# A change to a kernel

A Trainium2 kernel in raw Bass. Each change is traced through the code before it is run; then its result is given, and at the end why.

## The inputs

From the reference program:

~~~python
kernel_name = 'mk_dlrm_tower_d1_rec_r8_6a60c3'
~~~

The reference program's inputs, by name, type and shape:

~~~text
dense_ctx: float32 [512, 16]
ids: int32 [512, 39]
tbl_0: float32 [125000, 16]
tbl_1: float32 [1000, 16]
tbl_2: float32 [1000, 16]
tbl_3: float32 [1250, 16]
tbl_4: float32 [1250, 16]
tbl_5: float32 [1000, 16]
tbl_6: float32 [125000, 16]
tbl_7: float32 [125000, 16]
tbl_8: float32 [1250, 16]
tbl_9: float32 [1250, 16]
tbl_10: float32 [12500, 16]
tbl_11: float32 [1000, 16]
tbl_12: float32 [12500, 16]
tbl_13: float32 [125000, 16]
tbl_14: float32 [1250, 16]
tbl_15: float32 [1250, 16]
tbl_16: float32 [1000, 16]
tbl_17: float32 [1250, 16]
tbl_18: float32 [125000, 16]
tbl_19: float32 [1000, 16]
tbl_20: float32 [1000, 16]
tbl_21: float32 [1000, 16]
tbl_22: float32 [12500, 16]
tbl_23: float32 [1250, 16]
tbl_24: float32 [1250, 16]
tbl_25: float32 [1250, 16]
tbl_26: float32 [125000, 16]
tbl_27: float32 [1250, 16]
tbl_28: float32 [1000, 16]
tbl_29: float32 [125000, 16]
tbl_30: float32 [125000, 16]
tbl_31: float32 [12500, 16]
tbl_32: float32 [12500, 16]
tbl_33: float32 [1250, 16]
tbl_34: float32 [125000, 16]
tbl_35: float32 [1250, 16]
tbl_36: float32 [1000, 16]
tbl_37: float32 [1000, 16]
tbl_38: float32 [12500, 16]
W_top1: float32 [400, 512]
b_top1: float32 [512]
W_top2: float32 [512, 256]
b_top2: float32 [256]
W_top3: float32 [256, 1]
L0_rec_f0: float32 [1521, 128]
L0_rec_f1: float32 [4992, 128]
L0_rec_f2: float32 [4992, 128]
~~~

## The kernel

This version passes the check below.

~~~python
import numpy as np
import concourse.bass as bass
from concourse import mybir
from contextlib import ExitStack
B, F, D, M = 512, 39, 16, 128
P = 128
BLOCKS = B // P
TB = P // D
CHUNKS = 4
TILES = 4
CPOS = TILES * P
CB = TILES * TB
LO = 64
KX = LO + F
SH = 3
NT = 7
NSHIFT = (F + 1) // 2
PR = SH * F
FG = 4
NG = 10
ZF = TB * F
ZC = ZF + TB
PAD = 2 * TB
H1, H2 = 512, 256
DC = 16
def fields(g):
    return range(FG * g, min(FG * (g + 1), F))
ACT_GROUPS = [g for g in range(NG) if g % 2 == 0]
DVE_GROUPS = [g for g in range(NG) if g % 2 == 1]
NA, ND = len(ACT_GROUPS), len(DVE_GROUPS)
DVE_FIELDS = sum(len(fields(g)) for g in DVE_GROUPS)
SLOTS = TILES * NG
T_SLOT = {2: 0, 4: 1, 6: 2, 8: 3}
X0T_SLOT = 12
REP_SLOT = 13
ROLL_SLOT = {14 + 2 * t: t for t in range(NT)}
L0_SLOT = {19 + 2 * t: t for t in range(NT)}
X1_SLOT = 33
def program(nc, ids, tables, w0a, w0b, w1, w2, wt1, bt1, wt2, bt2, wt3, ctx_t, sel_d, selt_d, ident_d, mask_d, out):
    f32 = mybir.dt.float32
    f32r = mybir.dt.float32r
    i32 = mybir.dt.int32
    ALU = mybir.AluOpType
    ACT = mybir.ActivationFunctionType
    AX = mybir.AxisListType
    stack = ExitStack()
    with stack:
        def sb(name, shape, dt=f32):
            return stack.enter_context(nc.sbuf_tensor(name, shape, dt))
        def pb(name):
            return stack.enter_context(nc.psum_tensor(name, [P, 512], f32))
        def sem(name):
            return stack.enter_context(nc.semaphore(name))
        w1h = sb("w1h", [P, F, M], f32r)
        w1l = sb("w1l", [P, F, M], f32r)
        w2s = sb("w2s", [P, F, M])
        z_all = sb("z_all", [P, F, PAD + B])
        w1raw = z_all[:, :, :].rearrange("p f b -> p (f b)")[:, 0:F * M]
        w0braw = z_all[0:PR, :, :].rearrange("p f b -> p (f b)")[:, F * M:F * M + NT * M]
        selraw = z_all[0:KX, :, :].rearrange("p f b -> p (f b)")[:, 7000:7000 + (NT + 1) * PR]
        seltraw = z_all[0:KX, :, :].rearrange("p f b -> p (f b)")[:, 8000:8000 + F + 1]
        w0s = sb("w0s", [PR, NT, M])
        x1h = sb("x1h", [P, 2, CPOS], f32r)
        x1l = sb("x1l", [P, 2, CPOS], f32r)
        xs = sb("xs", [P, P, D], f32r)
        sel = sb("sel", [KX, NT + 1, PR], f32r)
        selt = sb("selt", [KX, F + 1], f32r)
        ident = sb("ident", [P, P])
        mask = sb("mask", [P, TB])
        bdiag = sb("bdiag", [P, TILES, ZC])
        x0t = sb("x0t", [P, 2, TILES, F + 1])
        cur1 = sb("cur1", [P, TILES, M])
        acc = sb("acc", [P, 2, M])
        fold = sb("fold", [P, 2, FG * M])
        psum_a = sb("psum_a", [P, 2, M])
        out0 = sb("out0", [P, B])
        out1 = sb("out1", [P, PAD + B])
        idx = sb("idx", [P, F], i32)
        b1c = sb("b1c", [P, H1 // P])
        b2c = sb("b2c", [P, H2 // P])
        w3c = sb("w3c", [P, H2 // P])
        ctx_sb = sb("ctx_sb", [DC, B])
        yrow = sb("yrow", [1, B])
        arena = sb("arena", [P, 22528 // 4])
        prod = arena[:, 0:2560].rearrange("p (s f m) -> p s f m", s=5, f=FG)
        rep = arena[0:PR, 2560:3072]
        z = arena[0:PR, 3072:4608].rearrange("p (s n) -> p s n", s=3)
        emb = arena[:, 4608:4608 + F * D].rearrange("p (f d) -> p f d", d=D)
        wt1_sb = arena[:, 0:2048].rearrange("p (k n) -> p k n", k=4)
        wt2_sb = arena[:, 2048:3072].rearrange("p (k n) -> p k n", k=4)
        h1 = arena[:, 3072:5120].rearrange("p (k n) -> p k n", k=4)
        out2 = arena[:, 5120:5632]
        h2 = fold
        ya = [pb("ya0"), pb("ya1")]
        yd = [pb("yd0"), pb("yd1")]
        roll = [pb("roll0"), pb("roll1")]
        c0 = pb("c0")
        misc = pb("misc")
        idx_in = sem("idx_in")
        const_in = sem("const_in")
        w1_in = sem("w1_in")
        late_in = sem("late_in")
        mlp_in = sem("mlp_in")
        emb_in = sem("emb_in")
        out_done = sem("out_done")
        pads_zero = sem("pads_zero")
        startup = sem("startup")
        sel_ready = sem("sel_ready")
        w0_ready = sem("w0_ready")
        w1h_ready = sem("w1h_ready")
        w1l_ready = sem("w1l_ready")
        emb_used = sem("emb_used")
        t_start = sem("t_start")
        misc_full = sem("misc_full")
        misc_free = sem("misc_free")
        xs_hi = sem("xs_hi")
        xs_ready = sem("xs_ready")
        x0t_ready = sem("x0t_ready")
        rep_full = sem("rep_full")
        rep_ready = sem("rep_ready")
        roll_full = sem("roll_full")
        z_ready = sem("z_ready")
        l0_done = sem("l0_done")
        x1_hi = sem("x1_hi")
        x1_ready = sem("x1_ready")
        ya_full = sem("ya_full")
        ya_free = sem("ya_free")
        yd_full = sem("yd_full")
        yd_free = sem("yd_free")
        prod_ready = sem("prod_ready")
        prod_free = sem("prod_free")
        acc_step = sem("acc_step")
        fold_step = sem("fold_step")
        asum_ready = sem("asum_ready")
        bdiag_ready = sem("bdiag_ready")
        cur1_ready = sem("cur1_ready")
        z_in = sem("z_in")
        o2_full = sem("o2_full")
        o2_ready = sem("o2_ready")
        h1_full = sem("h1_full")
        h1_ready = sem("h1_ready")
        h2_full = sem("h2_full")
        h2_ready = sem("h2_ready")
        y_full = sem("y_full")
        y_ready = sem("y_ready")
        block = stack.enter_context(nc.Block())
        def misc_base(bt, k):
            return bt * (5 * CHUNKS + 4) + 5 + 5 * k
        def misc_use(bt, k, what, n=0):
            extra = 4 if k == CHUNKS - 1 else 0
            at = {"t": 1 + n, "x0t": 2 + extra, "z": (0, 1 + extra, 3 + extra, 4 + extra)[n]}[what]
            return misc_base(bt, k) + at
        def z_use(bt, k, q, last):
            if last and k == CHUNKS - 1:
                return misc_base(bt, k) + q
            return misc_use(bt, k, "z", q)
        FLUSH = 5 + (BLOCKS - 1) * (5 * CHUNKS + 4) + 5 * (CHUNKS - 1) + TILES
        @block.sync
        def _(sp):
            sp.dma_start(idx[:], ids[0:P, :]).then_inc(idx_in, 16)
            sp.dma_start(selraw, sel_d).then_inc(const_in, 16)
            sp.dma_start(seltraw, selt_d).then_inc(const_in, 16)
            sp.dma_start(ident[:], ident_d).then_inc(const_in, 16)
            sp.dma_start(mask[:], mask_d).then_inc(const_in, 16)
            sp.dma_start(w0s[:].rearrange("p t m -> p (t m)"), w0a).then_inc(const_in, 16)
            sp.dma_start(w0braw, w0b).then_inc(const_in, 16)
            sp.dma_start(w1raw.rearrange("p (f m) -> p f m", m=M), w1.rearrange("(f g) m -> g f m", g=M)).then_inc(w1_in, 16)
            sp.dma_start(w2s[:], w2.rearrange("(f g) m -> g f m", g=M)).then_inc(late_in, 16)
            sp.dma_start(b1c[:], bt1).then_inc(late_in, 16)
            sp.dma_start(b2c[:], bt2).then_inc(late_in, 16)
            sp.dma_start(w3c[:], wt3).then_inc(late_in, 16)
            sp.dma_start(ctx_sb[:], ctx_t).then_inc(late_in, 16)
            with sp.Fori(0, BLOCKS - 1) as bt:
                sp.wait_ge(emb_in, bt * (16 * F) + 16 * F)
                sp.dma_start(idx[:], ids[bass.ds(bt * P + P, P), :]).then_inc(idx_in, 16)
            sp.wait_ge(cur1_ready, BLOCKS * 16 + 2)
            sp.wait_ge(x1_ready, BLOCKS * CHUNKS)
            sp.dma_start(wt1_sb[:, 0:3, :], wt1[0:3 * P, :].rearrange("(k p) n -> p k n", p=P)).then_inc(mlp_in, 16)
            sp.dma_start(wt1_sb[0:DC, 3, :], wt1[3 * P:3 * P + DC, :]).then_inc(mlp_in, 16)
            sp.dma_start(wt2_sb, wt2.rearrange("(k p) n -> p k n", p=P)).then_inc(mlp_in, 16)
            sp.wait_ge(y_ready, 1)
            sp.dma_start(out.rearrange("b o -> o b"), yrow[:]).then_inc(out_done, 16)
            sp.wait_ge(out_done, 16)
        @block.gpsimd
        def _(pool):
            def gather(f):
                nc.gpsimd.indirect_dma_start(emb[:, f, :], None, tables[f],
                                             bass.IndirectOffsetOnAxis(ap=idx[:, f:f + 1], axis=0)).then_inc(emb_in, 16)
            nc.gpsimd.memset(xs[32:LO, :, :].bitcast(f32), 0.0).then_inc(pads_zero, 1)
            pool.wait_ge(idx_in, 16)
            for f in range(F):
                gather(f)
            def tile_sum(tau, q, extra):
                s = q % 2
                steps = NA + 1
                for j in range(1, NA):
                    pool.wait_ge(prod_ready, tau * NA + j + 1)
                    if j == 1:
                        last = nc.gpsimd.tensor_tensor(fold[:, s, :], prod[:, 0, :, :].rearrange("p f m -> p (f m)"),
                                                       prod[:, 1, :, :].rearrange("p f m -> p (f m)"), ALU.add)
                        last.then_inc(fold_step, 1)
                    else:
                        pool.wait_ge(fold_step, tau * steps + j - 1)
                        last = nc.gpsimd.tensor_tensor(fold[:, s, :], fold[:, s, :],
                                                       prod[:, j, :, :].rearrange("p f m -> p (f m)"), ALU.add)
                        last.then_inc(fold_step, 1)
                    extra()
                pool.wait_ge(fold_step, tau * steps + NA - 1)
                pool.sem_inc(prod_free, NA)
                nc.gpsimd.tensor_tensor(fold[:, s, 0:2 * M], fold[:, s, 0:2 * M], fold[:, s, 2 * M:4 * M],
                                        ALU.add).then_inc(fold_step, 1)
                pool.wait_ge(fold_step, tau * steps + NA)
                pool.wait_ge(cur1_ready, tau + 1)
                nc.gpsimd.tensor_tensor(psum_a[:, s, :], fold[:, s, 0:M], fold[:, s, M:2 * M], ALU.add)\
                    .then_inc(asum_ready, 1)
                pool.sem_inc(fold_step, 1)
            def block_body(bt, last):
                queue = [] if last else list(range(F))
                every = 0
                def extra():
                    if queue:
                        gather(queue.pop(0))
                if not last:
                    pool.wait_ge(idx_in, bt * 16 + 32)
                    pool.wait_ge(emb_used, bt + 1)
                for t in range(CHUNKS * TILES):
                    tile_sum(bt * 16 + t, t % TILES, extra)
            with pool.Fori(0, BLOCKS - 1) as bt:
                block_body(bt, False)
            block_body(BLOCKS - 1, True)
        @block.scalar
        def _(act):
            act.sem_inc(ya_free, 2)
            act.sem_inc(misc_free, 1)
            act.wait_ge(const_in, 16 * 6)
            nc.scalar.activation(sel[:].rearrange("p t r -> p (t r)"), selraw, ACT.Copy).then_inc(sel_ready, 1)
            nc.scalar.activation(selt[:], seltraw, ACT.Copy).then_inc(sel_ready, 1)
            act.wait_ge(w1_in, 16)
            nc.scalar.activation(w1h[:].rearrange("p f m -> p (f m)"), w1raw, ACT.Copy).then_inc(w1h_ready, 1)
            def t_hi(n, use, j):
                act.wait_ge(misc_full, use + 1)
                act.wait_ge(pads_zero, 1)
                nc.scalar.activation(xs[0:F, :, 4 * j:4 * j + 4], misc[0:F, :].rearrange("p (d b) -> p b d", d=4), ACT.Copy)\
                    .then_inc(xs_hi, 1)
            def x0t_out(c, par, use, first=False):
                act.wait_ge(misc_full, use + 1)
                if not first:
                    act.wait_ge(yd_free, (c - 1) * (TILES * ND) + 2)
                nc.scalar.activation(x0t[:, par, :, :].rearrange("p q f -> p (q f)"), misc[:, 0:TILES * (F + 1)],
                                     ACT.Copy).then_inc(x0t_ready, 1)
                act.wait_ge(x0t_ready, c + 1)
                act.sem_inc(misc_free, 1)
            def rep_out(c):
                act.wait_ge(rep_full, c + 1)
                act.wait_ge(z_ready, c * NT)
                nc.scalar.activation(rep, roll[0][0:PR, :], ACT.Copy).then_inc(rep_ready, 1)
            def x1_hi_out(c, par):
                act.wait_ge(l0_done, c * NT + NT)
                nc.scalar.activation(x1h[:, par, :], c0[:], ACT.Copy).then_inc(x1_hi, 1)
            def z_out(col, use, cnt):
                act.wait_ge(misc_full, use + 1)
                nc.scalar.activation(z_all[:, :, bass.ds(col, TB)].rearrange("p f b -> p b f"),
                                     misc[:, 0:ZF].rearrange("p (b f) -> p b f", f=F), ACT.Copy).then_inc(z_in, 1)
                nc.scalar.activation(out1[:, bass.ds(col, TB)], misc[:, ZF:ZC], ACT.Copy).then_inc(z_in, 1)
                act.wait_ge(z_in, cnt)
                act.sem_inc(misc_free, 1)
            def products(tau, k, q, j):
                g = ACT_GROUPS[j]
                n = tau * NA + j
                bank = ya[(q * NA + j) % 2]
                act.wait_ge(ya_full, n + 1)
                act.wait_ge(prod_free, n + 1)
                for i, f in enumerate(fields(g)):
                    last = nc.scalar.activation(prod[:, j, i, :], bank[:, i * M:(i + 1) * M], ACT.Copy,
                                                scale=x0t[:, k % 2, q, f:f + 1])
                last.then_inc(prod_ready, 1)
                act.wait_ge(prod_ready, n + 1)
                act.sem_inc(ya_free, 1)
            for j in range(4):
                t_hi(j, j, j)
            x0t_out(0, 0, 4, first=True)
            rep_out(0)
            x1_hi_out(0, 0)
            def block_body(bt, last):
                for k in range(CHUNKS):
                    ahead = not (last and k == CHUNKS - 1)
                    c = bt * CHUNKS + k
                    par = (k + 1) % 2
                    for n in range(SLOTS):
                        q, g = divmod(n, NG)
                        tau = bt * 16 + (k * TILES + q)
                        if g == 1:
                            z_out(bt * P + (k * TILES + q) * TB, z_use(bt, k, q, last), tau * 2 + 2)
                        if ahead and k == CHUNKS - 1 and n - 1 in T_SLOT:
                            j = T_SLOT[n - 1]
                            t_hi(0, misc_use(bt, k, "t", j), j)
                        if ahead and n == X0T_SLOT + 1:
                            x0t_out(c + 1, par, misc_use(bt, k, "x0t"))
                        if ahead and n == REP_SLOT + 1:
                            rep_out(c + 1)
                        if ahead and n == X1_SLOT:
                            x1_hi_out(c + 1, par)
                        if g in ACT_GROUPS:
                            products(tau, k, q, ACT_GROUPS.index(g))
            with act.Fori(0, BLOCKS - 1) as bt:
                block_body(bt, False)
            block_body(BLOCKS - 1, True)
            for i in range(2):
                z_out(B + i * TB, FLUSH + i, 2 * (BLOCKS * 16 + 1 + i))
            act.wait_ge(late_in, 16 * 5)
            for i in range(H1 // P):
                act.wait_ge(h1_full, i + 1)
                nc.scalar.activation(h1[:, i, :], [ya[0], yd[0], ya[1], yd[1]][i][:], ACT.Relu, bias=b1c[:, i:i + 1])\
                    .then_inc(h1_ready, 1)
            for i in range(H2 // P):
                act.wait_ge(h2_full, i + 1)
                nc.scalar.activation(h2[:, i, :], roll[i][:], ACT.Relu, bias=b2c[:, i:i + 1]).then_inc(h2_ready, 1)
        @block.vector
        def _(dve):
            nc.vector.memset(cur1[:, 2:4, :], 0.0).then_inc(startup, 1)
            nc.vector.memset(acc[:, 1, :], 0.0).then_inc(startup, 1)
            nc.vector.memset(psum_a[:, 1, :], 0.0).then_inc(startup, 1)
            nc.vector.memset(bdiag[:, 2:4, :], 0.0).then_inc(startup, 1)
            dve.wait_ge(startup, 4)
            dve.sem_inc(cur1_ready, 1)
            dve.sem_inc(asum_ready, 1)
            dve.sem_inc(bdiag_ready, 2)
            dve.sem_inc(yd_free, 2)
            dve.sem_inc(prod_free, NA)
            dve.wait_ge(const_in, 16 * 6)
            for q in range(TILES):
                nc.vector.tensor_copy(bdiag[:, q, ZF:ZC], mask[:]).then_inc(startup, 1)
            nc.vector.tensor_tensor(w0s[:].rearrange("p t m -> p (t m)"), w0s[:].rearrange("p t m -> p (t m)"), w0braw,
                                    ALU.add).then_inc(w0_ready, 1)
            dve.wait_ge(w1h_ready, 1)
            nc.vector.tensor_tensor(w1l[:].rearrange("p f m -> p (f m)"), w1raw,
                                    w1h[:].rearrange("p f m -> p (f m)").bitcast(f32), ALU.subtract).then_inc(w1l_ready, 1)
            def t_lo(n, j):
                dve.wait_ge(xs_hi, n)
                nc.vector.tensor_tensor(xs[LO:KX, :, 4 * j:4 * j + 4], misc[0:F, :].rearrange("p (d b) -> p b d", d=4),
                                        xs[0:F, :, 4 * j:4 * j + 4].bitcast(f32), ALU.subtract).then_inc(xs_ready, 1)
                dve.wait_ge(xs_ready, n)
                dve.sem_inc(misc_free, 1)
            def pair_products(c, t):
                dve.wait_ge(rep_ready, c + 1)
                dve.wait_ge(roll_full, c * NT + t + 1)
                if t >= 3:
                    dve.wait_ge(l0_done, c * NT + t - 2)
                nc.vector.tensor_tensor(z[:, t % 3, :], roll[(t + 1) % 2][0:PR, :], rep, ALU.mult).then_inc(z_ready, 1)
            def x1_lo_out(c, par, sample):
                dve.wait_ge(x1_hi, c + 1)
                nc.vector.tensor_tensor(x1l[:, par, :], c0[:], x1h[:, par, :].bitcast(f32), ALU.subtract)
                nc.vector.tensor_reduce(out0[:, bass.ds(sample, CB)], c0[:].rearrange("p (b d) -> p b d", d=D),
                                        AX.X, ALU.add).then_inc(x1_ready, 1)
            def combine(tau, q):
                dve.wait_ge(asum_ready, tau + 2)
                nc.vector.tensor_tensor(cur1[:, q, :], acc[:, q % 2, :], psum_a[:, q % 2, :], ALU.add).then_inc(cur1_ready, 1)
            def make_bdiag(c, tau, k, q):
                dve.wait_ge(x0t_ready, c + 1)
                dve.wait_ge(misc_full, 0 + 1)
                xt = x0t[:, k % 2, q, 0:F].unsqueeze(1).broadcast_to([P, TB, F])
                mk = mask[:].unsqueeze(2).broadcast_to([P, TB, F])
                nc.vector.tensor_tensor(bdiag[:, q, 0:ZF].rearrange("p (b f) -> p b f", f=F), xt, mk, ALU.mult)\
                    .then_inc(bdiag_ready, 1)
            def accumulate(tau, k, q, j):
                g = DVE_GROUPS[j]
                n = tau * ND + j
                bank = yd[(q * ND + j) % 2]
                step = tau * DVE_FIELDS + (fields(g)[0] - FG * (j + 1))
                dve.wait_ge(yd_full, n + 1)
                for i, f in enumerate(fields(g)):
                    s = x0t[:, k % 2, q, f:f + 1]
                    y = bank[:, i * M:(i + 1) * M]
                    a = acc[:, q % 2, :]
                    if j == 0 and i == 0:
                        last = nc.vector.tensor_scalar(a, y, s, None, ALU.mult)
                    else:
                        dve.wait_ge(acc_step, step + i)
                        last = nc.vector.scalar_tensor_tensor(out=a, in0=y, scalar=s, in1=a, op0=ALU.mult, op1=ALU.add)
                    last.then_inc(acc_step, 1)
                dve.wait_ge(acc_step, step + len(fields(g)))
                dve.sem_inc(yd_free, 1)
            for j in range(4):
                t_lo(j + 1, j)
            for t in range(NT):
                pair_products(0, t)
            x1_lo_out(0, 0, 0)
            def block_body(bt, last):
                for k in range(CHUNKS):
                    ahead = not (last and k == CHUNKS - 1)
                    c = bt * CHUNKS + k
                    for n in range(SLOTS):
                        q, g = divmod(n, NG)
                        tau = bt * 16 + (k * TILES + q)
                        if g == 0:
                            dve.wait_ge(z_in, tau * 2)
                            make_bdiag(c, tau, k, q)
                        if g == 8:
                            combine(tau - 1, (q - 1) % TILES)
                        if ahead and k == CHUNKS - 1 and n - 1 in T_SLOT:
                            t_lo(bt * 4 + 4 + T_SLOT[n - 1] + 1, T_SLOT[n - 1])
                        if ahead and n - 2 in ROLL_SLOT:
                            pair_products(c + 1, ROLL_SLOT[n - 2])
                        if ahead and n == X1_SLOT + 1:
                            x1_lo_out(c + 1, (k + 1) % 2, bt * P + (k + 1) * CB)
                        if g in DVE_GROUPS:
                            accumulate(tau, k, q, DVE_GROUPS.index(g))
            with dve.Fori(0, BLOCKS - 1) as bt:
                block_body(bt, False)
            block_body(BLOCKS - 1, True)
            combine(BLOCKS * 16 - 1, 3)
            dve.wait_ge(o2_full, 1)
            nc.vector.tensor_copy(out2, c0[:]).then_inc(o2_ready, 1)
            dve.wait_ge(y_full, 1)
            nc.vector.tensor_copy(yrow[:], misc[0:1, :]).then_inc(y_ready, 1)
        @block.tensor
        def _(pe):
            mm = nc.tensor.matmul
            def transpose_embeddings(j, use):
                pe.wait_ge(misc_free, use + 1)
                pe.sem_inc(t_start, 1)
                for i in range(4):
                    d = 4 * j + i
                    last = nc.tensor.transpose(misc[0:F, i * P:(i + 1) * P], emb[:, :, d], ident[:])
                last.then_inc(misc_full, 1)
            def x0t_mm(bt1, k, use):
                pe.wait_ge(xs_ready, bt1 * 4 + 4)
                pe.wait_ge(misc_free, use + 1)
                xv = xs[0:KX, :, :].rearrange("p b d -> p (b d)")
                for q in range(TILES):
                    last = mm(misc[:, q * (F + 1):(q + 1) * (F + 1)], xv[:, k * CPOS + q * P:k * CPOS + (q + 1) * P],
                              selt[:], start=True, stop=True)
                last.then_inc(misc_full, 1)
            def select_mm(bank, s, k):
                xv = xs[0:KX, :, :].rearrange("p b d -> p (b d)")
                return mm(bank[0:PR, :], sel[:, s, :], xv[:, k * CPOS:(k + 1) * CPOS], start=True, stop=True)
            def rep_mm(c, k):
                pe.wait_ge(z_ready, c * NT)
                select_mm(roll[0], NT, k).then_inc(rep_full, 1)
            def roll_mm(c, t, k):
                if t == 1:
                    pe.wait_ge(rep_ready, c + 1)
                if t >= 2:
                    pe.wait_ge(z_ready, c * NT + t - 1)
                select_mm(roll[(t + 1) % 2], t, k).then_inc(roll_full, 1)
            def l0_mm(c, t):
                if t == 0:
                    pe.wait_ge(x1_ready, c)
                pe.wait_ge(z_ready, c * NT + t + 1)
                mm(c0[:], w0s[:, t, :], z[:, t % 3, :], start=(t == 0), stop=(t == NT - 1)).then_inc(l0_done, 1)
            def l1_mm(tau, k, q, g):
                f0, nf = fields(g)[0], len(fields(g))
                par = k % 2
                hi = x1h[:, par, q * P:(q + 1) * P]
                lo = x1l[:, par, q * P:(q + 1) * P]
                wh = w1h[:, f0:f0 + nf, :].rearrange("p f m -> p (f m)")
                wl = w1l[:, f0:f0 + nf, :].rearrange("p f m -> p (f m)")
                if g in ACT_GROUPS:
                    j = ACT_GROUPS.index(g)
                    bank, free, full, n = ya[(q * NA + j) % 2], ya_free, ya_full, tau * NA + j
                else:
                    j = DVE_GROUPS.index(g)
                    bank, free, full, n = yd[(q * ND + j) % 2], yd_free, yd_full, tau * ND + j
                pe.wait_ge(free, n + 1)
                o = bank[:, 0:nf * M]
                mm(o, hi, wh, start=True, stop=False)
                mm(o, hi, wl, start=False, stop=False)
                mm(o, lo, wh, start=False, stop=True).then_inc(full, 1)
            def z_mm(slot, q, use):
                pe.wait_ge(misc_free, use + 1)
                pe.wait_ge(bdiag_ready, slot + 1)
                pe.wait_ge(cur1_ready, slot + 1)
                mm(misc[:, 0:ZC], cur1[:, q, :], bdiag[:, q, :], start=True, stop=True).then_inc(misc_full, 1)
            pe.wait_ge(const_in, 16 * 6)
            pe.wait_ge(pads_zero, 1)
            pe.wait_ge(emb_in, 16 * F)
            for j in range(4):
                transpose_embeddings(j, j)
            pe.sem_inc(emb_used, 1)
            pe.wait_ge(sel_ready, 2)
            x0t_mm(0, 0, 4)
            rep_mm(0, 0)
            pe.wait_ge(w0_ready, 1)
            roll_mm(0, 0, 0)
            roll_mm(0, 1, 0)
            for t in range(NT):
                l0_mm(0, t)
                if t + 2 < NT:
                    roll_mm(0, t + 2, 0)
            pe.wait_ge(w1h_ready, 1)
            pe.wait_ge(w1l_ready, 1)
            pe.wait_ge(startup, 8)
            def block_body(bt, last):
                for k in range(CHUNKS):
                    ahead = not (last and k == CHUNKS - 1)
                    c = bt * CHUNKS + k
                    nk = (k + 1) % CHUNKS
                    nbt = bt + 1 if k == CHUNKS - 1 else bt
                    pe.wait_ge(x1_ready, c + 1)
                    for n in range(SLOTS):
                        q, g = divmod(n, NG)
                        tau = bt * 16 + (k * TILES + q)
                        if g == 0:
                            z_mm(tau, (q - 2) % TILES, z_use(bt, k, q, last))
                        if ahead and k == CHUNKS - 1 and n in T_SLOT:
                            if T_SLOT[n] == 0:
                                pe.wait_ge(emb_in, bt * (16 * F) + 32 * F)
                            transpose_embeddings(T_SLOT[n], misc_use(bt, k, "t", T_SLOT[n]))
                        if ahead and n == X0T_SLOT:
                            x0t_mm(nbt, nk, misc_use(bt, k, "x0t"))
                            if k == CHUNKS - 1:
                                pe.sem_inc(emb_used, 1)
                        if ahead and n == REP_SLOT:
                            rep_mm(c + 1, nk)
                        if ahead and n in ROLL_SLOT:
                            roll_mm(c + 1, ROLL_SLOT[n], nk)
                        if ahead and n in L0_SLOT:
                            l0_mm(c + 1, L0_SLOT[n])
                        l1_mm(tau, k, q, g)
            with pe.Fori(0, BLOCKS - 1) as bt:
                block_body(bt, False)
            block_body(BLOCKS - 1, True)
            for i in range(2):
                z_mm(BLOCKS * 16 + i, 2 + i, FLUSH + i)
            pe.wait_ge(late_in, 16 * 5)
            pe.wait_ge(z_in, 2 * (BLOCKS * 16 + 2))
            for f in range(F):
                last = mm(c0[:], w2s[:, f, :], z_all[:, f, PAD:], start=(f == 0), stop=(f == F - 1))
            last.then_inc(o2_full, 1)
            pe.wait_ge(mlp_in, 16 * 3)
            pe.wait_ge(yd_free, BLOCKS * 16 * ND + 2)
            pe.wait_ge(ya_free, BLOCKS * 16 * NA + 2)
            banks = [ya[0], yd[0], ya[1], yd[1]]
            for i in range(H1 // P):
                cols = slice(i * P, (i + 1) * P)
                mm(banks[i][:], wt1_sb[:, 0, cols], out0[:], start=True, stop=False)
                mm(banks[i][:], wt1_sb[:, 1, cols], out1[:, PAD:], start=False, stop=False)
                mm(banks[i][:], wt1_sb[0:DC, 3, cols], ctx_sb[:], start=False, stop=False)
            pe.wait_ge(o2_ready, 1)
            for i in range(H1 // P):
                cols = slice(i * P, (i + 1) * P)
                mm(banks[i][:], wt1_sb[:, 2, cols], out2, start=False, stop=True).then_inc(h1_full, 1)
            for kk in range(H1 // P):
                pe.wait_ge(h1_ready, kk + 1)
                for i in range(H2 // P):
                    last = mm(roll[i][:], wt2_sb[:, kk, i * P:(i + 1) * P], h1[:, kk, :], start=(kk == 0),
                              stop=(kk == H1 // P - 1))
                    if kk == H1 // P - 1:
                        last.then_inc(h2_full, 1)
            for kk in range(H2 // P):
                pe.wait_ge(h2_ready, kk + 1)
                last = mm(misc[0:1, :], w3c[:, kk:kk + 1], h2[:, kk, :], start=(kk == 0), stop=(kk == H2 // P - 1))
            last.then_inc(y_full, 1)
def pair_rows():
    f = np.arange(F)
    return [(f * F + (f + s) % F, ((f + s) % F) * F + f) for s in range(NSHIFT)]
def selections():
    s = np.zeros((KX, NT + 1, PR), np.float32)
    for t in range(NT + 1):
        for j in range(SH):
            shift = 0 if t == NT else SH * t + j
            if shift >= NSHIFT:
                continue
            for f in range(F):
                g = (f + shift) % F
                s[g, t, j * F + f] = s[LO + g, t, j * F + f] = 1.0
    return s
def kernel(**inputs):
    import concourse.bacc as _bacc
    from concourse.bass_utils import run_bass_kernel_spmd as _run
    a = {k: np.ascontiguousarray(v) for k, v in inputs.items()}
    w0 = a["L0_rec_f0"]
    w0a = np.zeros((PR, NT, M), w0.dtype)
    w0b = np.zeros((PR, NT, M), w0.dtype)
    for s, (ra, rb) in enumerate(pair_rows()):
        t, j = divmod(s, SH)
        w0a[j * F:(j + 1) * F, t] = w0[ra]
        if s:
            w0b[j * F:(j + 1) * F, t] = w0[rb]
    selt = np.zeros((KX, F + 1), np.float32)
    selt[np.arange(F), np.arange(F)] = selt[LO + np.arange(F), np.arange(F)] = 1.0
    mask = (np.arange(P)[:, None] // D == np.arange(TB)[None, :]).astype(np.float32)
    arrays = {"ids": a["ids"]}
    for f in range(F):
        arrays[f"tbl_{f}"] = a[f"tbl_{f}"]
    arrays.update(
        w0a=w0a.reshape(PR, NT * M), w0b=w0b.reshape(PR, NT * M), w1=a["L0_rec_f1"], w2=a["L0_rec_f2"],
        wt1=a["W_top1"], bt1=np.ascontiguousarray(a["b_top1"].reshape(-1, P).T),
        wt2=a["W_top2"], bt2=np.ascontiguousarray(a["b_top2"].reshape(-1, P).T),
        wt3=np.ascontiguousarray(a["W_top3"].reshape(-1, P).T), ctx_t=np.ascontiguousarray(a["dense_ctx"].T),
        sel=selections().reshape(KX, (NT + 1) * PR), selt=selt, ident=np.eye(P, dtype=np.float32), mask=mask)
    nc = _bacc.Bacc("TRN2", target_bir_lowering=False, num_devices=1)
    d = {k: nc.dram_tensor(f"in_{k}", v.shape, mybir.dt.from_np(v.dtype), kind="ExternalInput").ap()
         for k, v in arrays.items()}
    out = nc.dram_tensor("out_y", (B, 1), mybir.dt.float32, kind="ExternalOutput").ap()
    program(nc, d["ids"], [d[f"tbl_{f}"] for f in range(F)], d["w0a"], d["w0b"], d["w1"], d["w2"], d["wt1"], d["bt1"],
            d["wt2"], d["bt2"], d["wt3"], d["ctx_t"], d["sel"], d["selt"], d["ident"], d["mask"], out)
    r = _run(nc, [{f"in_{k}": v for k, v in arrays.items()}], core_ids=[0])
    return r.results[0]["out_y"]
~~~

## The check

Each version is built for the chip and then run in the instruction-level simulator with its race detector on. The run must end, and the outputs must be finite and agree with the reference within bounds. A version can fail by a data race, a semaphore race, a deadlock, NaN or inf, wrong values, a read of memory that it has not written, or a refusal by the build. The simulator fills memory that was never written with NaN and refuses most reads of bytes that still belong to an earlier tile.

## Change 1, to the kernel above

~~~diff
--- before.py
+++ after.py
@@ -29,6 +29,7 @@
 DVE_GROUPS = [g for g in range(NG) if g % 2 == 1]
 NA, ND = len(ACT_GROUPS), len(DVE_GROUPS)
 DVE_FIELDS = sum(len(fields(g)) for g in DVE_GROUPS)
+FOLDS = NA
 SLOTS = TILES * NG
 T_SLOT = {2: 0, 4: 1, 6: 2, 8: 3}
 X0T_SLOT = 12
@@ -70,9 +71,8 @@
         bdiag = sb("bdiag", [P, TILES, ZC])
         x0t = sb("x0t", [P, 2, TILES, F + 1])
         cur1 = sb("cur1", [P, TILES, M])
-        acc = sb("acc", [P, 2, M])
+        acc = sb("acc", [P, 2, 2, M])
         fold = sb("fold", [P, 2, FG * M])
-        psum_a = sb("psum_a", [P, 2, M])
         out0 = sb("out0", [P, B])
         out1 = sb("out1", [P, PAD + B])
         idx = sb("idx", [P, F], i32)
@@ -124,15 +124,12 @@
         x1_hi = sem("x1_hi")
         x1_ready = sem("x1_ready")
         ya_full = sem("ya_full")
-        ya_free = sem("ya_free")
         yd_full = sem("yd_full")
-        yd_free = sem("yd_free")
         prod_ready = sem("prod_ready")
-        prod_free = sem("prod_free")
         acc_step = sem("acc_step")
         fold_step = sem("fold_step")
-        asum_ready = sem("asum_ready")
         bdiag_ready = sem("bdiag_ready")
+        half_step = sem("half_step")
         cur1_ready = sem("cur1_ready")
         z_in = sem("z_in")
         o2_full = sem("o2_full")
@@ -192,28 +189,22 @@
                 gather(f)
             def tile_sum(tau, q, extra):
                 s = q % 2
-                steps = NA + 1
-                for j in range(1, NA):
-                    pool.wait_ge(prod_ready, tau * NA + j + 1)
-                    if j == 1:
-                        last = nc.gpsimd.tensor_tensor(fold[:, s, :], prod[:, 0, :, :].rearrange("p f m -> p (f m)"),
-                                                       prod[:, 1, :, :].rearrange("p f m -> p (f m)"), ALU.add)
-                        last.then_inc(fold_step, 1)
-                    else:
-                        pool.wait_ge(fold_step, tau * steps + j - 1)
-                        last = nc.gpsimd.tensor_tensor(fold[:, s, :], fold[:, s, :],
-                                                       prod[:, j, :, :].rearrange("p f m -> p (f m)"), ALU.add)
-                        last.then_inc(fold_step, 1)
+                total = fold[:, s, :]
+                base = (tau + 1) * FOLDS
+                def group(j):
+                    return prod[:, j, :, :].rearrange("p f m -> p (f m)")
+                pool.wait_ge(prod_ready, tau * NA + 4)
+                pool.wait_ge(cur1_ready, tau + 1)
+                nc.gpsimd.tensor_tensor(total, group(0), group(1), ALU.add).then_inc(fold_step, 1)
+                extra()
+                for j in range(2, NA):
+                    pool.wait_ge(prod_ready, tau * NA + j + 3)
+                    pool.wait_ge(fold_step, base + j - 1)
+                    nc.gpsimd.tensor_tensor(total, total, group(j), ALU.add).then_inc(fold_step, 1)
                     extra()
-                pool.wait_ge(fold_step, tau * steps + NA - 1)
-                pool.sem_inc(prod_free, NA)
+                pool.wait_ge(fold_step, base + NA - 1)
                 nc.gpsimd.tensor_tensor(fold[:, s, 0:2 * M], fold[:, s, 0:2 * M], fold[:, s, 2 * M:4 * M],
                                         ALU.add).then_inc(fold_step, 1)
-                pool.wait_ge(fold_step, tau * steps + NA)
-                pool.wait_ge(cur1_ready, tau + 1)
-                nc.gpsimd.tensor_tensor(psum_a[:, s, :], fold[:, s, 0:M], fold[:, s, M:2 * M], ALU.add)\
-                    .then_inc(asum_ready, 1)
-                pool.sem_inc(fold_step, 1)
             def block_body(bt, last):
                 queue = [] if last else list(range(F))
                 every = 0
@@ -230,8 +221,8 @@
             block_body(BLOCKS - 1, True)
         @block.scalar
         def _(act):
-            act.sem_inc(ya_free, 2)
             act.sem_inc(misc_free, 1)
+            act.sem_inc(prod_ready, 2)
             act.wait_ge(const_in, 16 * 6)
             nc.scalar.activation(sel[:].rearrange("p t r -> p (t r)"), selraw, ACT.Copy).then_inc(sel_ready, 1)
             nc.scalar.activation(selt[:], seltraw, ACT.Copy).then_inc(sel_ready, 1)
@@ -245,7 +236,7 @@
             def x0t_out(c, par, use, first=False):
                 act.wait_ge(misc_full, use + 1)
                 if not first:
-                    act.wait_ge(yd_free, (c - 1) * (TILES * ND) + 2)
+                    act.wait_ge(acc_step, c * (TILES * DVE_FIELDS) + (1 - TILES) * DVE_FIELDS)
                 nc.scalar.activation(x0t[:, par, :, :].rearrange("p q f -> p (q f)"), misc[:, 0:TILES * (F + 1)],
                                      ACT.Copy).then_inc(x0t_ready, 1)
                 act.wait_ge(x0t_ready, c + 1)
@@ -269,13 +260,11 @@
                 n = tau * NA + j
                 bank = ya[(q * NA + j) % 2]
                 act.wait_ge(ya_full, n + 1)
-                act.wait_ge(prod_free, n + 1)
+                act.wait_ge(fold_step, tau * FOLDS + max(j, 1))
                 for i, f in enumerate(fields(g)):
                     last = nc.scalar.activation(prod[:, j, i, :], bank[:, i * M:(i + 1) * M], ACT.Copy,
                                                 scale=x0t[:, k % 2, q, f:f + 1])
                 last.then_inc(prod_ready, 1)
-                act.wait_ge(prod_ready, n + 1)
-                act.sem_inc(ya_free, 1)
             for j in range(4):
                 t_hi(j, j, j)
             x0t_out(0, 0, 4, first=True)
@@ -318,15 +307,14 @@
         @block.vector
         def _(dve):
             nc.vector.memset(cur1[:, 2:4, :], 0.0).then_inc(startup, 1)
-            nc.vector.memset(acc[:, 1, :], 0.0).then_inc(startup, 1)
-            nc.vector.memset(psum_a[:, 1, :], 0.0).then_inc(startup, 1)
+            nc.vector.memset(acc[:, 1, :, :], 0.0).then_inc(startup, 1)
+            nc.vector.memset(fold[:, 1, 0:2 * M], 0.0).then_inc(startup, 1)
             nc.vector.memset(bdiag[:, 2:4, :], 0.0).then_inc(startup, 1)
             dve.wait_ge(startup, 4)
             dve.sem_inc(cur1_ready, 1)
-            dve.sem_inc(asum_ready, 1)
+            dve.sem_inc(fold_step, FOLDS)
+            dve.sem_inc(acc_step, DVE_FIELDS)
             dve.sem_inc(bdiag_ready, 2)
-            dve.sem_inc(yd_free, 2)
-            dve.sem_inc(prod_free, NA)
             dve.wait_ge(const_in, 16 * 6)
             for q in range(TILES):
                 nc.vector.tensor_copy(bdiag[:, q, ZF:ZC], mask[:]).then_inc(startup, 1)
@@ -353,8 +341,13 @@
                 nc.vector.tensor_reduce(out0[:, bass.ds(sample, CB)], c0[:].rearrange("p (b d) -> p b d", d=D),
                                         AX.X, ALU.add).then_inc(x1_ready, 1)
             def combine(tau, q):
-                dve.wait_ge(asum_ready, tau + 2)
-                nc.vector.tensor_tensor(cur1[:, q, :], acc[:, q % 2, :], psum_a[:, q % 2, :], ALU.add).then_inc(cur1_ready, 1)
+                dve.wait_ge(fold_step, (tau + 2) * FOLDS)
+                dve.wait_ge(acc_step, (tau + 2) * DVE_FIELDS)
+                both = acc[:, q % 2, :, :]
+                nc.vector.tensor_tensor(both.rearrange("p c m -> p (c m)"), both.rearrange("p c m -> p (c m)"),
+                                        fold[:, q % 2, 0:2 * M], ALU.add).then_inc(half_step, 1)
+                dve.wait_ge(half_step, tau + 2)
+                nc.vector.tensor_tensor(cur1[:, q, :], both[:, 0, :], both[:, 1, :], ALU.add).then_inc(cur1_ready, 1)
             def make_bdiag(c, tau, k, q):
                 dve.wait_ge(x0t_ready, c + 1)
                 dve.wait_ge(misc_full, 0 + 1)
@@ -366,20 +359,18 @@
                 g = DVE_GROUPS[j]
                 n = tau * ND + j
                 bank = yd[(q * ND + j) % 2]
-                step = tau * DVE_FIELDS + (fields(g)[0] - FG * (j + 1))
+                step = (tau + 1) * DVE_FIELDS + (fields(g)[0] - FG * (j + 1))
                 dve.wait_ge(yd_full, n + 1)
                 for i, f in enumerate(fields(g)):
                     s = x0t[:, k % 2, q, f:f + 1]
                     y = bank[:, i * M:(i + 1) * M]
-                    a = acc[:, q % 2, :]
-                    if j == 0 and i == 0:
+                    a = acc[:, q % 2, i % 2, :]
+                    if j == 0 and i < 2:
                         last = nc.vector.tensor_scalar(a, y, s, None, ALU.mult)
                     else:
-                        dve.wait_ge(acc_step, step + i)
+                        dve.wait_ge(acc_step, step + i - 1)
                         last = nc.vector.scalar_tensor_tensor(out=a, in0=y, scalar=s, in1=a, op0=ALU.mult, op1=ALU.add)
                     last.then_inc(acc_step, 1)
-                dve.wait_ge(acc_step, step + len(fields(g)))
-                dve.sem_inc(yd_free, 1)
             for j in range(4):
                 t_lo(j + 1, j)
             for t in range(NT):
@@ -457,11 +448,13 @@
                 wl = w1l[:, f0:f0 + nf, :].rearrange("p f m -> p (f m)")
                 if g in ACT_GROUPS:
                     j = ACT_GROUPS.index(g)
-                    bank, free, full, n = ya[(q * NA + j) % 2], ya_free, ya_full, tau * NA + j
+                    bank, full, n = ya[(q * NA + j) % 2], ya_full, tau * NA + j
+                    pe.wait_ge(prod_ready, n + 1)
                 else:
                     j = DVE_GROUPS.index(g)
-                    bank, free, full, n = yd[(q * ND + j) % 2], yd_free, yd_full, tau * ND + j
-                pe.wait_ge(free, n + 1)
+                    bank, full, n = yd[(q * ND + j) % 2], yd_full, tau * ND + j
+                    done = sum(len(fields(x)) for x in DVE_GROUPS[:j - 1]) if j else -len(fields(DVE_GROUPS[-1]))
+                    pe.wait_ge(acc_step, (tau + 1) * DVE_FIELDS + done)
                 o = bank[:, 0:nf * M]
                 mm(o, hi, wh, start=True, stop=False)
                 mm(o, hi, wl, start=False, stop=False)
@@ -528,8 +521,8 @@
                 last = mm(c0[:], w2s[:, f, :], z_all[:, f, PAD:], start=(f == 0), stop=(f == F - 1))
             last.then_inc(o2_full, 1)
             pe.wait_ge(mlp_in, 16 * 3)
-            pe.wait_ge(yd_free, BLOCKS * 16 * ND + 2)
-            pe.wait_ge(ya_free, BLOCKS * 16 * NA + 2)
+            pe.wait_ge(acc_step, (BLOCKS * 16 + 1) * DVE_FIELDS)
+            pe.wait_ge(prod_ready, BLOCKS * 16 * NA + 2)
             banks = [ya[0], yd[0], ya[1], yd[1]]
             for i in range(H1 // P):
                 cols = slice(i * P, (i + 1) * P)
~~~

### Trace

1. Hunks in order.
- `FOLDS = NA` gives 5.
- `acc` becomes [P, 2, 2, M], and `psum_a` goes.
- `ya_free`, `yd_free`, `prod_free` and `asum_ready` go, and `half_step` comes.
- `tile_sum` changes its counts on `fold_step`, and its `cur1_ready` wait moves first.
- Scalar: `prod_ready` is seeded with 2. `x0t_out` waits on `acc_step`, and `products` waits on `fold_step`.
- Vector: other memsets, `fold_step` seeded with 5, `acc_step` with 19. `combine` has two adds, and `accumulate` alternates two lanes.
- Tensor: `l1_mm` and the tail wait on `prod_ready` and `acc_step`.

2. Constants. ACT groups 0, 2, 4, 6, 8 hold 4 fields each. DVE groups 1, 3, 5, 7 hold 4 and group 9 holds 3, so `DVE_FIELDS` = 19. Space: `acc` grows by 1024 bytes per partition and `psum_a` frees 1024, so the net is zero.

3. `fold_step` on Pool. One add for groups 0 and 1, three for j = 2..4, and one half fold make 5 per tile, which matches FOLDS. With `base = (tau + 1) * FOLDS`, tile 0 starts at 5. The add for j = 2 waits for 6, j = 3 for 7, j = 4 for 8, and the half fold waits for `base + NA - 1` = 9 and leaves 10. Tile 63 starts at 320 and leaves 325. Every in-place add follows its producer's completion, which the Trainium skill's GPSIMD page asks for only across cores but which holds here everywhere.

4. Are the products present when Pool reads them? Product n leaves `prod_ready` at n + 3. The wait `tau * NA + 4` is product tau*5+1, so groups 0 and 1 are in. The wait `tau * NA + j + 3` is product tau*5+j. Both are exact.

5. Can Scalar overwrite a `prod` slot too soon? It waits for `tau * FOLDS + max(j, 1)`. Tile tau-1 has base tau*5; its first add, reaching base+1, reads slots 0 and 1, and slot j is read by the add that reaches base+j. For tau = 30, j = 3 the wait is 153, exactly tile 29's add of group 3. The slot is free.

6. `fold_step` is raised by two engines. Could a Pool increment come before Vector's 5 and meet a wait in its place? Vector raises `cur1_ready` before `fold_step`, so Pool's `cur1_ready` wait alone does not order them. Pool's first add also needs `prod_ready` at 4, hence products 0 and 1, and product 0 waits for `fold_step` at `max(0, 1)` = 1. Only Vector's seed can give that 1. The chain seed, product, Pool add is therefore ordered, and `max(j, 1)` closes the question. `prod_ready` is raised by Scalar only and `acc_step` by Vector only.

7. The half buffers of `fold`. Tile tau writes `fold[:, tau % 2]`, last read by `combine(tau - 2)`. `cur1_ready` is seeded 1 and `combine(t)` leaves t + 3, so the wait `tau + 1` is met by `combine(tau - 2)`. Its second add follows `half_step`, so the first add, which reads `fold`, is complete. For tile 1 the wait is 2, `combine(-1)`, which also covers the memset of `fold[:, 1, 0:2 * M]`. Tile 0 writes half 0, which nothing else touches.

8. `combine`. For tau = -1 it waits for 5 and 19, both seeded, reads the zeroed half 1 of `acc` and `fold` (256 columns each, both set), and waits for `half_step` 1 after its own first increment. For tau = 63 the waits are 325, 1235 and 65; the totals are 5+320, 19+64*19 = 1235, and 65 calls. The value is both lanes plus the folded 256 columns, then the two 128-column halves added: all 39 fields once. The operands are 256-wide fp32 SBUF at partition 0, legal for Vector.

9. `accumulate`. `fields(g)[0] - FG * (j + 1)` is 8j+4-4j-4 = 4j. Op m = 4j+i waits for (tau+1)*19 + m - 1, so ops 0..m-2 of the tile are complete. The lane is `i % 2`; earlier groups are of length 4, so op m-2 is the last writer of its lane. The Trainium skill's VectorE page warns that a same-engine read after write needs a semaphore, and this wait supplies it. Ops 0 and 1 start both lanes with `tensor_scalar`. Group 9's ops are 16, 17, 18 in lanes 0, 1, 0, which continues correctly.

10. Do those starting ops overtake `combine(tau - 2)` reading the same `acc` half? That combine is issued at g = 8 of tile tau-1, before group 9. Group 9's op i = 2 waits for base+17, so op 16, issued behind the combine on the strict FIFO engine, had finished. The first add's write is already covered by `half_step`. No overlap remains.

11. `ya` banks. n parity gives the bank, and product n-2 leaves `prod_ready` at n+1, just what `pe.wait_ge(prod_ready, n + 1)` asks. For n = 0 and 1 the seed 2 serves.

12. `yd` banks. The previous user is n-2. For j = 0, `done` = -3: acc_step (tau+1)*19-3 means groups 0..3 of tile tau-1 are finished, and group 3 is the user. For j = 1, `done` = 0: all of tile tau-1, including group 4. For j = 4, `done` = 12: groups 0..2, the user being group 2. Tile 0 needs 16, 19, 23, 27, 31. The bank in use by Vector is always the other one, so no PSUM collision follows.

13. `x0t_out`. For chunk c the parity was last used by chunk c-2, so 4(c-1) tiles must be done: 19 + 76(c-1) = 76c - 57. The code gives c*76 - 3*19, the same; c = 1 needs 19, c = 15 needs 1083. Scalar's own readers are older in its queue, and their products were observed through `fold_step`. Vector's `make_bdiag` precedes the counted ops in its queue.

14. Deadlock? Product (tau, j) needs tile tau-1's fold j, which needs `combine(tau - 3)`, issued in Vector tile tau-2 and needing tile tau-3's folds. Each edge points to an older tile. `combine(tau - 1)` needs products of tau-1, whose matmuls precede tile tau's on Tensor. Scalar's `z_out` in tile tau needs `combine(tau - 2)`, older again. `extra()` still runs 4 times per tile, 64 for 39 gathers, well ahead of slot 2 of chunk 3.

15. The tail. Tensor waits for 1235 and 64*5+2 = 322, the exact totals. Sync overwrites `prod` after `cur1_ready` 66, which `combine(63)` gives only after Pool's last fold. `h2 = fold` is written long after that chain. No wait on a removed semaphore is left in the printed code.

16. Weighing. Nothing found stands against the change. The riskiest new access is Pool's first add into `fold[:, s, :]` while Vector reads `fold` directly, closed by `pool.wait_ge(cur1_ready, tau + 1)`; next is the shared `fold_step` seed, closed by `max(j, 1)`. The forecast is that the version will pass, with some risk left in how the detector views the two raisers of `fold_step`.

Verdict before the run: it passes the check (chance of passing: 90 in 100).

### Result

The version passed the check.

## Why change 1 passed

A near version failed with a data race:

~~~text
RaceCondition: Single-core race (core 0)
READ(acc) without proper synchronization with prior op WRITE(acc) which is DVE instruction #41, but this READ is only synchronized with DVE instructions through #38.
Prior Instruction I-3020 : DVE TensorTensor wait:S[acc_step]>=R[DVE_tmp_2949] out=[dt.float32@acc_set+256:[[512, 128], [1, 256]]] in=[dt.float32@acc_set+256:[[512, 128], [1, 256]], dt.float32@fold_set+512:[[1024, 128], [1, 256]]] op=AluOpType.add  update:S[half_step]++1
[cut]
~~~

From that version to this one:

~~~diff
--- before.py
+++ after.py
@@ -315,5 +315,4 @@
             dve.sem_inc(fold_step, FOLDS)
             dve.sem_inc(acc_step, DVE_FIELDS)
-            dve.sem_inc(half_step, 1)
             dve.sem_inc(bdiag_ready, 2)
             dve.wait_ge(const_in, 16 * 6)
~~~

The easiest place to break is `combine`. Its first add now writes `both` in `acc`, and the next Vector instruction reads `both[:, 0, :]` and `both[:, 1, :]`. The VectorE page of the Trainium skill says that program order does not make such a same-engine read after write safe. The line that does is `dve.wait_ge(half_step, tau + 2)`.

`half_step` has no seed here, and each call adds 1 through its first add. `combine(-1)` waits for 1, which only its own add can give. `combine(63)` waits for 65, and it is the 65th call. The wait is exact in every call.

The near version differs by `dve.sem_inc(half_step, 1)`. With it, `combine(-1)` finds its 1 already there, and every later call's wait is met by the call before it. The add that writes `acc` is then not awaited before its own call reads `acc`.

The message fits. The prior operation, I-3020, is the `TensorTensor` that writes `acc_set+256` and has `update:S[half_step]++1`. The refused operation is a READ of `acc`, likely the add into `cur1`. It was ordered only through DVE instruction #38, while the write is #41. The rule comes from the message and from the skill page; the count comes from the code.

On a chip. No chip run of this version is shown, and a pass in the simulator leaves that open.

The trace in hindsight. The forecast was right. Step 8 decided it: it has `combine` wait "for `half_step` 1 after its own first increment", and it matches 65 with 65 calls at the end. Recounting the other numbers gives the same values: 325 and 1235 for the last `combine`, 322 for the tail, 1083 for `x0t_out` at c = 15, and 16, 19, 23, 27, 31 for the tile 0 `yd` waits. 

Step 16 ranked the `fold` reuse and the shared `fold_step` seed as riskiest; the near version broke at `half_step`, which step 8 had already closed. The pass settles the doubt about two engines raising `fold_step`, as far as the checker goes.

To carry over. When an in-place Vector add gets its own semaphore for a read by the next Vector instruction, count the seed and every increment, and check that the first call's wait can be met only by that call's own add. A seed of one that the waits do not count lets every wait be met before that call's own add is done.
